# A change to a kernel

A Trainium2 kernel in raw Bass. Each change is traced through the code before it is run; then its result is given, and at the end why.

## The inputs

From the reference program:

~~~python
kernel_name = 'mk_xattn_seq_d4_seqx_r8_248a11'
~~~

The reference program's inputs, by name, type and shape:

~~~text
x: float32 [8, 128, 128]
ctx_2048: float32 [8, 128, 256]
mask_S_fk1: float32 [128]
mask_S_fk0: float32 [128]
L0_xattn_wq: float32 [128, 128]
L0_xattn_wk: float32 [256, 32]
L0_xattn_wv: float32 [256, 32]
L0_xattn_wo: float32 [128, 128]
L0_xattn_norm_w: float32 [128]
L1_xattn_Wq: float32 [128, 1024]
L1_xattn_Wk: float32 [256, 1024]
L1_xattn_Wv: float32 [256, 1024]
L1_xattn_Wo: float32 [1024, 128]
L1_xattn_bo: float32 [128]
L1_xattn_token_indices_A: int32 [2]
L1_xattn_token_indices_B: int32 [2]
L2_xattn_Wq: float32 [128, 1024]
L2_xattn_Wk: float32 [256, 1024]
L2_xattn_Wv: float32 [256, 1024]
L2_xattn_Wo: float32 [1024, 128]
L2_xattn_bo: float32 [128]
L2_xattn_token_indices_A: int32 [2]
L2_xattn_token_indices_B: int32 [2]
L3_xattn_wq: float32 [128, 128]
L3_xattn_wk: float32 [256, 32]
L3_xattn_wv: float32 [256, 32]
L3_xattn_wo: float32 [128, 128]
L3_xattn_norm_w: float32 [128]
~~~

## The kernel

This version passes the check below.

~~~python
from contextlib import ExitStack
import numpy as np
import concourse.bass as bass
from concourse import mybir
ALU = mybir.AluOpType
ACT = mybir.ActivationFunctionType
F32 = mybir.dt.float32
F32R = mybir.dt.float32r
I32 = mybir.dt.int32
P = 128
B, T, C = 8, 128, 128
S, CT = 128, 256
HEADS = 16
WIDE_D, NARROW_D = 64, 8
KV_HEADS = 4
REP = HEADS // KV_HEADS
INNER = HEADS * WIDE_D
SUPPRESS = 20.0
NARROW_SCALE = float(1.0 / np.sqrt(np.float32(NARROW_D)))
EPS = 1e-5
CC = CT // P
IC = INNER // P
BANK = 512
PAIRS = B // 2
PAIR = 2 * S
NARROW = (0, 3)
LAYER_MASKS = 2 * 2
HUGE = 3.0e38
KV_C = KV_HEADS * NARROW_D
PART = KV_HEADS * NARROW_D
STACK = 3 * PART
NQ, NO = 0, 2 * REP * STACK
NARROW_COLS = NO + 2 * C
NK, NV = 0, 2 * CC * STACK
NARROW_KV = NV + 2 * CC * KV_C
PIECE = CC * BANK
WQ, WO = 0, INNER
QO_COLS = INNER + IC * C
ROWS = [(2 * turn + p, l) for turn in range(2) for l in range(4) for p in range(2)]
JOBS = [(l, 2 * p + b) for p, l in ROWS for b in range(2)]
NJOBS = len(JOBS)
NARROW_JOBS = [n for n, (l, b) in enumerate(JOBS) if l in NARROW]
WIDE_ROWS = [(p, l) for p, l in ROWS if l not in NARROW]
NARROW_ROWS = [(p, l) for p, l in ROWS if l in NARROW]
KV_RING = 3
KD_RING = 2
PROBS_RING = 3
PROBST_RING = 3
FILLS = {
    -1: ["kn0.0"],
    0: ["vn0"], 1: ["k0.0", "kn1.0"], 2: ["k0.1", "k0.2"], 3: ["k0.3", "v0.0"], 4: ["vn1", "v0.1"],
    5: ["v0.2", "bias"], 6: ["v0.3", "k1.0"], 7: ["k1.1", "k1.2"],
    8: ["k1.3"], 9: ["v1.0"], 10: ["v1.1", "kn0.3"], 11: ["v1.2", "vn2"], 12: ["v1.3", "k2.0"], 13: ["k2.1"],
    14: ["k2.2"], 15: ["k2.3", "v2.0"], 16: ["v2.1", "k3.0"], 17: ["k3.1"], 18: ["v2.2", "k3.2"], 19: ["v2.3"],
    20: ["k3.3"], 21: ["v3.0"], 22: ["v3.1"], 23: ["v3.2", "kn1.3"],
    24: ["v3.3"], 25: ["k4.0", "kn2.0"], 26: ["k4.1", "vn3"], 27: ["k4.2"], 28: ["k4.3"], 29: ["v4.0", "kn3.0"],
    30: ["v4.1", "v4.2"], 31: ["v4.3"], 32: ["k5.0", "k5.1"], 33: ["k5.2"], 34: ["k5.3", "v5.0"], 35: ["v5.1"],
    36: ["v5.2", "v5.3"], 37: ["k6.0"], 38: ["k6.1", "k6.2"], 39: ["k6.3", "v6.0"],
    41: ["v6.1"], 43: ["kn2.3", "v6.2"], 44: ["v6.3"], 45: ["k7.0"], 46: ["k7.1"], 47: ["k7.2"], 48: ["k7.3"],
    50: ["v7.0"], 52: ["v7.1"], 53: ["kn3.3"], 54: ["v7.2"], 55: ["v7.3"],
}
FILL_ORDER = [name for t in sorted(FILLS) for name in FILLS[t]]
LAST_FILL = max(FILLS)
KN_ORDER = [name for name in FILL_ORDER if name.startswith("kn")]
def fill_bank(name):
    return FILL_ORDER.index(name) % 2
def fill_count(name):
    return FILL_ORDER.index(name) // 2 + 1
def job(n):
    return JOBS[n] if 0 <= n < NJOBS else (None, None)
def is_narrow(n):
    return 0 <= n < NJOBS and JOBS[n][0] in NARROW
def is_wide(n):
    return 0 <= n < NJOBS and JOBS[n][0] not in NARROW
def uses(n, h):
    return sum(2 if is_wide(m) else 1 for m in range(n)) + (h + 1 if is_wide(n) else 1)
def scores_bank(o):
    return "fill" if o >= LAST_FILL + 2 and o % 2 == 1 else "scores"
def previous_scores(o):
    return next((m for m in range(o - 1, -1, -1) if scores_bank(m) == scores_bank(o)), None)
def query_half(n):
    return 2 * n - 3 if n >= 2 and is_narrow(n - 1) else 2 * n - 2
def narrow_index(n):
    return NARROW_JOBS.index(n)
def build(nc, xT, ctxT, narrow_w, narrow_kv, kv_w, qo_w, small, tokens, outT):
    with ExitStack() as ctx:
        def sb(name, shape, dt=F32):
            return ctx.enter_context(nc.sbuf_tensor(name, shape, dt))
        def sem(name):
            return ctx.enter_context(nc.semaphore(name))
        def pair(name):
            return [sem(f"{name}_{i}") for i in range(2)]
        def bank(name):
            return ctx.enter_context(nc.psum_tensor(name, [P, BANK], F32))
        scores_ps = [bank(f"scores_ps{i}") for i in range(2)]
        pt_ps = [bank(f"pt_ps{i}") for i in range(2)]
        fill_ps = [bank(f"fill_ps{i}") for i in range(2)]
        v_ps, q_ps = bank("v_ps"), bank("q_ps")
        banks = {"scores": scores_ps, "fill": fill_ps}
        y_ps, ms_ps = v_ps[:, 0:T], v_ps[:, T:T + 2]
        wn = sb("wn", [P, NARROW_COLS])
        wn_hi = sb("wn_hi", [P, NARROW_KV], F32R)
        wn_lo = sb("wn_lo", [P, NARROW_KV], F32R)
        w_qo = sb("w_qo", [P, 2, QO_COLS])
        w_hi = sb("w_hi", [P, 8, PIECE], F32R)
        w_lo = sb("w_lo", [P, 8, PIECE], F32R)
        smalls = sb("smalls", [P, P + REP + 4 + 2 + 1])
        identity = smalls[:, 0:P]
        rep_mask = smalls[:, P:P + REP]
        vec = smalls[:, P + REP:P + REP + 4]
        mask = smalls[:, P + REP + 4:P + REP + 6]
        key_index = smalls[:, P + REP + 6:]
        tok_i = sb("tok_i", [P, LAYER_MASKS, 2], I32)
        tok_f = sb("tok_f", [P, LAYER_MASKS, 4])
        suppress = sb("suppress", [P, 2])
        col_bias = sb("col_bias", [P, 2, S])
        no_bias = sb("no_bias", [P, 1])
        mean_w = sb("mean_w", [P, P])
        half_power = sb("half_power", [P, 1])
        x = sb("x", [P, B, T])
        x_sq = sb("x_sq", [P, 2, T])
        rms = sb("rms", [P, 2])
        inv_rms = sb("inv_rms", [P, 2])
        c_hi = sb("c_hi", [P, PAIRS, CC, PAIR], F32R)
        c_lo = sb("c_lo", [P, PAIRS, CC, PAIR], F32R)
        kT = sb("kT", [P, KV_RING, IC, PAIR])
        v = sb("v", [P, KV_RING, 2, INNER])
        kn_raw = sb("kn_raw", [P, 2, PAIR])
        kn = sb("kn", [P, 2, PAIR], F32R)
        kd = sb("kd", [P, KD_RING, KV_HEADS, S], F32R)
        vn = sb("vn", [P, B, 2, KV_C])
        v_narrow = sb("v_narrow", [P, 2, KV_HEADS * (PART + NARROW_D)])
        qT = sb("qT", [P, IC, T])
        qn = sb("qn", [P, 2, REP, T], F32R)
        oT = sb("oT", [P, IC, T])
        probs = sb("probs", [P, PROBS_RING, 2, BANK])
        probsT = sb("probsT", [P, PROBST_RING, 2, BANK])
        negmax = sb("negmax", [P, 2, 2, 4])
        rowsum = sb("rowsum", [P, 2, 2, 4])
        inv = sb("inv", [P, 2, 2, 4])
        keys_space = [kT[:, i].rearrange("p c t -> p (c t)") for i in range(KV_RING)]
        values_space = [v[:, i].rearrange("p b i -> p (b i)") for i in range(KV_RING)]
        PIECE_SPACE = [keys_space[1], keys_space[1], keys_space[2], keys_space[2],
                       values_space[1], values_space[1], keys_space[2], keys_space[2]]
        piece_in = [PIECE_SPACE[i][:, i % 2 * PIECE:(i % 2 + 1) * PIECE] for i in range(8)]
        CONTEXT_SPACE = [values_space[0], values_space[0], values_space[2], values_space[2]]
        c_in = [CONTEXT_SPACE[p][:, p % 2 * CC * PAIR:(p % 2 + 1) * CC * PAIR].rearrange("p (c t) -> p c t", c=CC)
                for p in range(PAIRS)]
        wn_in = oT[:].rearrange("p c t -> p (c t)")[:, 0:NARROW_KV]
        scratch = qT[:].rearrange("p c t -> p (c t)")
        diagonals = scratch[:, 0:2 * 2 * S].rearrange("p (j s) -> p j s", j=4)
        hits = sb("hits", [P, 2, 2])
        only_a = sb("only_a", [P, 2])
        tokens_loaded, smalls_loaded, qo_loaded = sem("tokens_loaded"), sem("smalls_loaded"), pair("qo_loaded")
        narrow_q_loaded, narrow_o_loaded, narrow_kv_loaded = (
            pair("narrow_q_loaded"), sem("narrow_o_loaded"), sem("narrow_kv_loaded"))
        x_loaded = [sem(f"x_loaded_{p}") for p in range(2)]
        c_loaded = [sem(f"c_loaded_{p}") for p in range(PAIRS)]
        piece_loaded = [sem(f"piece_loaded_{i}") for i in range(8)]
        narrow_hi, narrow_lo, norms_folded = sem("narrow_hi"), sem("narrow_lo"), sem("norms_folded")
        piece_hi = sem("piece_hi")
        piece_lo = [sem("piece_lo_0"), sem("piece_lo_1"), sem("piece_lo_2")]
        c_rounded, c_split = sem("c_rounded"), sem("c_split")
        rest_rounded, rest_split = sem("rest_rounded"), sem("rest_split")
        ones_made, zeros_made, setup_step, diagonals_made, bias_made = (
            sem("ones_made"), sem("zeros_made"), sem("setup_step"), sem("diagonals_made"), sem("bias_made"))
        sq_ready, rms_out, rms_made = sem("sq_ready"), sem("rms_out"), sem("rms_made")
        fill_full, fill_read = pair("fill_full"), pair("fill_read")
        kn_rounded, kn_split, kd_made, vn_made = sem("kn_rounded"), sem("kn_split"), sem("kd_made"), sem("vn_made")
        q_full, q_read, ms_full = sem("q_full"), sem("q_read"), sem("ms_full")
        qn_hi_made, qn_lo_made = sem("qn_hi_made"), sem("qn_lo_made")
        scores_full, scores_read = pair("scores_full"), pair("scores_read")
        exps_made, inv_made, probs_made = pair("exps_made"), pair("inv_made"), pair("probs_made")
        pt_full, pt_read = pair("pt_full"), pair("pt_read")
        v_full, v_read = sem("v_full"), sem("v_read")
        y_full, y_read = sem("y_full"), sem("y_read")
        out_stored = sem("out_stored")
        HALVES = [(n, h) for n in range(NJOBS + 2) for h in range(2)]
        def valid(o):
            return 0 <= o < 2 * NJOBS
        def scalar_copy(o):
            return valid(o) and is_narrow(o // 2)
        block = ctx.enter_context(nc.Block())
        @block.sync
        def _(sp):
            def piece(i):
                sp.dma_start(piece_in[i], kv_w[:, i]).then_inc(piece_loaded[i], 16)
            def context(p):
                sp.dma_start(c_in[p], ctxT[:, :, p * PAIR:(p + 1) * PAIR]).then_inc(c_loaded[p], 16)
            def narrow_q(n):
                cols = slice(NQ + n * REP * STACK, NQ + (n + 1) * REP * STACK)
                sp.dma_start(wn[:, cols], narrow_w[:, cols]).then_inc(narrow_q_loaded[n], 16)
            context(0)
            narrow_q(0)
            sp.dma_start(x[:, 0:2], xT[:, 0:2 * T].rearrange("c (b t) -> c b t", b=2)).then_inc(x_loaded[0], 16)
            piece(0)
            piece(1)
            context(1)
            sp.dma_start(wn[:, NO:], narrow_w[:, NO:]).then_inc(narrow_o_loaded, 16)
            narrow_q(1)
            piece(2)
            piece(3)
            sp.dma_start(x[:, 2:], xT[:, 2 * T:].rearrange("c (b t) -> c b t", b=B - 2)).then_inc(x_loaded[1], 16)
            sp.dma_start(w_qo[:, 0], qo_w[:, 0]).then_inc(qo_loaded[0], 16)
            piece(4)
            piece(5)
            context(2)
            context(3)
            for i in range(6, 8):
                sp.wait_ge(piece_lo[0], 4)
                piece(i)
            sp.dma_start(w_qo[:, 1], qo_w[:, 1]).then_inc(qo_loaded[1], 16)
            for n in range(NJOBS):
                l, b = job(n)
                if l == 3:
                    sp.wait_ge(y_read, n + 1)
                    sp.dma_start(outT[:, b * T:(b + 1) * T], x[:, b, :]).then_inc(out_stored, 16)
            sp.wait_ge(out_stored, 16 * B)
        @block.gpsimd
        def _(pool):
            def split_context(p):
                if p > 1:
                    pool.wait_ge(c_loaded[p], 16)
                    nc.gpsimd.tensor_copy(c_hi[:, p], c_in[p]).then_inc(rest_rounded, 1)
                pool.wait_ge(rest_rounded, p)
                nc.gpsimd.tensor_tensor(c_lo[:, p], c_in[p], c_hi[:, p].bitcast(F32),
                                        ALU.subtract).then_inc(rest_split, 1)
            def split_keys(name):
                i = KN_ORDER.index(name)
                pool.wait_ge(fill_read[fill_bank(name)], fill_count(name))
                nc.gpsimd.tensor_copy(kn[0:STACK, i % 2], kn_raw[0:STACK, i % 2]).then_inc(kn_rounded, 1)
                pool.wait_ge(kn_rounded, i + 1)
                low = slice(2 * PART, STACK)
                nc.gpsimd.tensor_tensor(kn[low, i % 2], kn_raw[low, i % 2], kn[low, i % 2].bitcast(F32), ALU.subtract
                                        ).then_inc(kn_split, 1)
            def diagonal_keys(n):
                l, b = job(n)
                i, order = narrow_index(n), KN_ORDER.index(f"kn{b // 2}.{l}")
                pool.wait_ge(kn_split, order + 1)
                if i >= KD_RING:
                    pool.wait_ge(scores_full[1], 2 * NARROW_JOBS[i - KD_RING] + 2)
                keys = kn[0:STACK, order % 2, b % 2 * S:(b % 2 + 1) * S].bitcast(F32)
                shape = [STACK, KV_HEADS, S]
                nc.gpsimd.tensor_tensor(kd[0:STACK, i % KD_RING], keys.unsqueeze(1).broadcast_to(shape),
                                        rep_mask[0:STACK].unsqueeze(2).broadcast_to(shape), ALU.mult).then_inc(kd_made, 1)
            def narrow_values(n):
                l, b = job(n)
                i, name = narrow_index(n), f"vn{b // 2}"
                pool.wait_ge(fill_read[fill_bank(name)], fill_count(name))
                if i >= 2:
                    m = NARROW_JOBS[i - 2]
                    pool.wait_ge(v_full, uses(m, 1))
                place = v_narrow[:, i % 2].rearrange("p (g s) -> p g s", g=KV_HEADS)[:, :, 0:NARROW_D]
                values = vn[:, b, NARROW.index(l)].rearrange("p (g d) -> p g d", g=KV_HEADS)
                nc.gpsimd.tensor_copy(place, values).then_inc(vn_made, 1)
            def inverse_root(n):
                pool.wait_ge(rms_out, narrow_index(n) + 1)
                nc.gpsimd.tensor_tensor(inv_rms[:, n % 2:n % 2 + 1], rms[:, n % 2:n % 2 + 1], half_power[:],
                                        ALU.pow).then_inc(rms_made, 1)
            def square(n):
                l, b = job(n)
                if l == 0:
                    pool.wait_ge(x_loaded[0 if b < 2 else 1], 16)
                else:
                    pool.wait_ge(y_read, JOBS.index((2, b)) + 1)
                if narrow_index(n) >= 2:
                    pool.wait_ge(ms_full, narrow_index(n) - 1)
                nc.gpsimd.tensor_tensor(x_sq[:, n % 2, :], x[:, b, :], x[:, b, :], ALU.mult).then_inc(sq_ready, 1)
            def normalise(o, side):
                pool.wait_ge(inv_made[side], o + 1)
                p4 = probs[:, o % PROBS_RING, side, :].rearrange("p (h k) -> p h k", h=4)
                nc.gpsimd.tensor_tensor(
                    p4, p4, inv[:, o % 2, side, :].unsqueeze(2).broadcast_to([P, 4, S]), ALU.mult,
                ).then_inc(probs_made[side], 1)
            def split_piece(i):
                pool.wait_ge(piece_hi, i + 1)
                nc.gpsimd.tensor_tensor(w_lo[:, i], piece_in[i], w_hi[:, i].bitcast(F32),
                                        ALU.subtract).then_inc(piece_lo[1], 1)
            def keys_half(n):
                return {0: None, 1: None, 2: 1}.get(n, 2 * n - 4)
            def half(o):
                if valid(o):
                    normalise(o, 0)
                    normalise(o, 1)
                for n in NARROW_JOBS:
                    if o == 2 * n - 2 and n > 0:
                        inverse_root(n)
                    if o == 2 * n - 4 and n >= 2:
                        square(n)
                    if o == keys_half(n):
                        if job(n)[1] % 2 == 0:
                            split_keys(f"kn{job(n)[1] // 2}.{job(n)[0]}")
                        diagonal_keys(n)
                    if o == 2 * n:
                        narrow_values(n)
                if o in (3, 4):
                    split_piece(o + 1)
                if o == 9:
                    split_context(2)
                if o == 10:
                    split_context(3)
            nc.gpsimd.memset(half_power[:], -0.5)
            nc.gpsimd.memset(mean_w[:], 1.0 / C).then_inc(ones_made, 1)
            nc.gpsimd.memset(v_narrow[:], 0.0).then_inc(zeros_made, 1)
            pool.wait_ge(zeros_made, 1)
            square(0)
            pool.wait_ge(smalls_loaded, 16)
            diagonal_keys(0)
            inverse_root(0)
            square(1)
            diagonal_keys(1)
            split_context(1)
            for n, h in HALVES:
                half(2 * n + h)
        @block.scalar
        def _(act):
            def round_piece(i):
                act.wait_ge(piece_loaded[i], 16)
                nc.scalar.activation(w_hi[:, i], piece_in[i], ACT.Copy).then_inc(piece_hi, 1)
            def fill_out(name):
                bank, count = fill_bank(name), fill_count(name)
                source = fill_ps[bank]
                act.wait_ge(fill_full[bank], count)
                if name.startswith("kn"):
                    i = KN_ORDER.index(name)
                    if i == 0:
                        nc.scalar.activation(kn[0:STACK, 0], source[0:STACK, 0:PAIR], ACT.Copy).then_inc(kn_rounded, 1)
                        return
                    if i >= 2:
                        before = KN_ORDER[i - 2]
                        last = max(n for n, (l, b) in enumerate(JOBS) if f"kn{b // 2}.{l}" == before)
                        act.wait_ge(kd_made, narrow_index(last) + 1)
                    nc.scalar.activation(kn_raw[0:STACK, i % 2], source[0:STACK, 0:PAIR], ACT.Copy).then_inc(fill_read[bank], 1)
                    return
                if name.startswith("vn"):
                    p = int(name[2])
                    nc.scalar.activation(vn[:, 2 * p:2 * p + 2].rearrange("p b l c -> p (b l c)"),
                                         source[:, 0:2 * 2 * KV_C], ACT.Copy).then_inc(fill_read[bank], 1)
                    return
                f, m = int(name[1]), int(name[3])
                if m == 0 and f == 0 and name[0] == "v":
                    act.wait_ge(rest_split, 1)
                if m == 0 and f == 1:
                    act.wait_ge(*((piece_lo[0], 2) if name[0] == "k" else (piece_lo[1], 2)))
                if m == 0 and f == 2:
                    act.wait_ge(*((piece_lo[2], 2) if name[0] == "k" else (rest_split, 3)))
                if name[0] == "k":
                    dst = kT[:, f % KV_RING, 2 * m:2 * m + 2, :].rearrange("p c t -> p (c t)")
                else:
                    dst = v[:, f % KV_RING, m // 2, m % 2 * BANK:(m % 2 + 1) * BANK]
                nc.scalar.activation(dst, source[:], ACT.Copy).then_inc(fill_read[bank], 1)
            def wide_queries(n, h):
                if n == 4:
                    act.wait_ge(bias_made, 1)
                act.wait_ge(q_full, uses(n, h))
                nc.scalar.activation(qT[:, 4 * h:4 * h + 4, :], q_ps[:].rearrange("p (c t) -> p c t", c=4),
                                     ACT.Copy, scale=-WIDE_D ** -0.5).then_inc(q_read, 1)
            def exponentials(o, side):
                act.wait_ge(scores_read[side], o + 1)
                for q in range(4):
                    e = probs[:, o % PROBS_RING, side, q * S:(q + 1) * S]
                    last = nc.scalar.activation(e, e, ACT.Exp, scale=-1.0, bias=negmax[:, o % 2, side, q:q + 1],
                                                accum_out=rowsum[:, o % 2, side, q:q + 1])
                last.then_inc(exps_made[side], 1)
            def half(n, h):
                o = 2 * n + h
                if h == 0 and is_wide(n):
                    wide_queries(n, 1)
                if h == 1 and is_wide(n + 1):
                    wide_queries(n + 1, 0)
                for name in FILLS.get(o - 1, [])[1:]:
                    if name != "bias":
                        fill_out(name)
                if valid(o):
                    exponentials(o, 0)
                if scalar_copy(o - 2):
                    act.wait_ge(pt_full[1], o - 1)
                    nc.scalar.activation(probsT[:, (o - 2) % PROBST_RING, 1, :], pt_ps[1][:], ACT.Copy).then_inc(pt_read[1], 1)
                if valid(o):
                    exponentials(o, 1)
                for name in FILLS.get(o, [])[:1]:
                    fill_out(name)
                if o in (0, 1):
                    round_piece(o + 2)
                if 3 <= o <= 6:
                    round_piece(o + 1)
            act.dma_start(smalls[:], small).then_inc(smalls_loaded, 16)
            act.dma_start(wn_in, narrow_kv).then_inc(narrow_kv_loaded, 16)
            act.dma_start(tok_i[:].rearrange("p l t -> p (l t)"), tokens.broadcast_to([P, 2 * LAYER_MASKS])
                          ).then_inc(tokens_loaded, 16)
            act.wait_ge(narrow_kv_loaded, 16)
            nc.scalar.activation(wn_hi[:], wn_in, ACT.Copy).then_inc(narrow_hi, 1)
            act.wait_ge(c_loaded[0], 16)
            nc.scalar.activation(c_hi[:, 0], c_in[0], ACT.Copy).then_inc(c_rounded, 1)
            fill_out("kn0.0")
            round_piece(0)
            round_piece(1)
            act.wait_ge(c_loaded[1], 16)
            nc.scalar.activation(c_hi[:, 1], c_in[1], ACT.Copy).then_inc(rest_rounded, 1)
            for n, h in HALVES:
                half(n, h)
        @block.vector
        def _(dve):
            steps = [0]
            def setup(ins):
                steps[0] += 1
                ins.then_inc(setup_step, 1)
                dve.wait_ge(setup_step, steps[0])
            def norm_weights(n):
                dve.wait_ge(narrow_q_loaded[n], 16)
                wq = wn[:, NQ + n * REP * STACK:NQ + (n + 1) * REP * STACK]
                nc.vector.tensor_scalar(wq, wq, vec[:, n:n + 1], None, ALU.mult).then_inc(norms_folded, 1)
            def match_tokens():
                dve.wait_ge(tokens_loaded, 16)
                setup(nc.vector.tensor_copy(tok_f[:, :, 0:2], tok_i[:]))
                setup(nc.vector.tensor_scalar(tok_f[:, :, 2:4], tok_f[:, :, 0:2], float(S), None, ALU.add))
                setup(nc.vector.tensor_scalar(tok_f[:], tok_f[:], key_index, None, ALU.is_equal))
                setup(nc.vector.tensor_reduce(hits[:].rearrange("p l m -> p (l m)"), tok_f[:], mybir.AxisListType.X, ALU.max))
                setup(nc.vector.tensor_scalar(only_a[:], hits[:, :, 1], -1.0, 1.0, ALU.mult, ALU.add))
                setup(nc.vector.tensor_tensor(only_a[:], only_a[:], hits[:, :, 0], ALU.mult))
                for j in range(4):
                    on = hits[:, j, 1:2] if j < 2 else only_a[:, j - 2:j - 1]
                    nc.vector.tensor_scalar(diagonals[:, j, :], identity, on, None, ALU.mult).then_inc(diagonals_made, 1)
            def column_bias():
                bank = fill_bank("bias")
                setup(nc.vector.tensor_scalar(suppress[:], mask, -SUPPRESS * C, SUPPRESS * C, ALU.mult, ALU.add))
                dve.wait_ge(fill_full[bank], fill_count("bias"))
                columns = fill_ps[bank][:].rearrange("p (j s) -> p j s", j=4)
                setup(nc.vector.tensor_scalar(col_bias[:], columns[:, 0:2], suppress[:, 1:2], None, ALU.mult))
                setup(nc.vector.scalar_tensor_tensor(
                    out=col_bias[:], in0=columns[:, 2:4], scalar=suppress[:, 0:1], in1=col_bias[:],
                    op0=ALU.mult, op1=ALU.add))
                dve.sem_inc(fill_read[bank], 1)
                dve.sem_inc(bias_made, 1)
            def split_piece(i):
                dve.wait_ge(piece_hi, i + 1)
                nc.vector.tensor_tensor(w_lo[:, i], piece_in[i], w_hi[:, i].bitcast(F32),
                                        ALU.subtract).then_inc(piece_lo[0 if i < 4 else 2], 1)
            def first_keys_rest():
                dve.wait_ge(kn_rounded, 1)
                low = slice(2 * PART, STACK)
                nc.vector.tensor_tensor(kn[low, 0], fill_ps[fill_bank("kn0.0")][low, 0:PAIR], kn[low, 0].bitcast(F32),
                                        ALU.subtract).then_inc(kn_split, 1)
                dve.wait_ge(kn_split, 1)
                dve.sem_inc(fill_read[fill_bank("kn0.0")], 1)
            def mean_out(n):
                dve.wait_ge(ms_full, narrow_index(n) + 1)
                nc.vector.tensor_scalar(rms[:, n % 2:n % 2 + 1], ms_ps[:, 0:1], EPS, None, ALU.add
                                        ).then_inc(rms_out, 1)
            def narrow_queries(n):
                use = narrow_index(n) + 1
                dve.wait_ge(q_full, uses(n, 0))
                all_parts = qn[0:STACK, n % 2].rearrange("p r t -> p (r t)")
                nc.vector.tensor_scalar(all_parts, q_ps[0:STACK, :], -NARROW_SCALE, None, ALU.mult).then_inc(qn_hi_made, 1)
                dve.wait_ge(qn_hi_made, use)
                low = slice(PART, 2 * PART)
                rest = qn[low, n % 2].rearrange("p r t -> p (r t)")
                nc.vector.scalar_tensor_tensor(
                    out=rest, in0=q_ps[low, :], scalar=-NARROW_SCALE, in1=rest.bitcast(F32),
                    op0=ALU.mult, op1=ALU.subtract).then_inc(qn_lo_made, 1)
                dve.wait_ge(qn_lo_made, use)
                dve.sem_inc(q_read, 1)
            def scores_out(o, side):
                n, h = o // 2, o % 2
                l, b = job(n)
                bias = no_bias[:].broadcast_to([P, S]) if l in NARROW else col_bias[:, l - 1, :]
                scale = inv_rms[:, n % 2:n % 2 + 1] if l in NARROW else 1.0
                if l in NARROW and h == 0 and side == 0:
                    dve.wait_ge(rms_made, narrow_index(n) + 1)
                dve.wait_ge(scores_full[side], o + 1)
                for q in range(4):
                    cols = slice(q * S, (q + 1) * S)
                    last = nc.vector.tensor_tensor_reduce(
                        out=probs[:, o % PROBS_RING, side, cols], in0=banks[scores_bank(o)][side][:, cols], in1=bias, scale=scale,
                        scalar=HUGE, op0=ALU.add, op1=ALU.min, accum_out=negmax[:, o % 2, side, q:q + 1])
                last.then_inc(scores_read[side], 1)
            def inverse_sums(o, side):
                dve.wait_ge(exps_made[side], o + 1)
                nc.vector.reciprocal(inv[:, o % 2, side, :], rowsum[:, o % 2, side, :]).then_inc(inv_made[side], 1)
            def transposes_out(o, side):
                dve.wait_ge(pt_full[side], o + 1)
                nc.vector.tensor_copy(probsT[:, o % PROBST_RING, side, :], pt_ps[side][:]).then_inc(pt_read[side], 1)
            def outputs_out(n, h):
                dve.wait_ge(v_full, uses(n, h))
                if is_narrow(n):
                    nc.vector.tensor_copy(oT[:, 0, :], v_ps[:, 0:T]).then_inc(v_read, 1)
                else:
                    nc.vector.tensor_copy(oT[:, 4 * h:4 * h + 4, :], v_ps[:].rearrange("p (c q) -> p c q", c=4)
                                          ).then_inc(v_read, 1)
            def add_input(n):
                l, b = job(n)
                dve.wait_ge(y_full, n + 1)
                if l in NARROW:
                    ins = nc.vector.tensor_tensor(x[:, b, :], y_ps, x[:, b, :], ALU.add)
                else:
                    ins = nc.vector.scalar_tensor_tensor(out=x[:, b, :], in0=y_ps, scalar=vec[:, l + 1:l + 2],
                                                         in1=x[:, b, :], op0=ALU.add, op1=ALU.add)
                ins.then_inc(y_read, 1)
            def half(n, h):
                o = 2 * n + h
                if h == 1 and n >= 2:
                    add_input(n - 2)
                if h == 1 and is_narrow(n + 1):
                    mean_out(n + 1)
                if valid(o):
                    scores_out(o, 0)
                if valid(o - 1):
                    inverse_sums(o - 1, 1)
                if valid(o):
                    scores_out(o, 1)
                if valid(o - 3) and (h == 0 or is_wide(n - 1)):
                    outputs_out((o - 3) // 2, (o - 3) % 2)
                for m in NARROW_JOBS:
                    if m > 0 and query_half(m) == o - 1:
                        narrow_queries(m)
                if valid(o - 2):
                    transposes_out(o - 2, 0)
                    if not scalar_copy(o - 2):
                        transposes_out(o - 2, 1)
                if o == 0:
                    split_piece(0)
                if valid(o):
                    inverse_sums(o, 0)
                if o in (0, 1, 2):
                    split_piece(o + 1)
                if o == 3:
                    match_tokens()
                if o == 4:
                    norm_weights(1)
                if o == 5:
                    column_bias()
                if o in (6, 7):
                    split_piece(o)
            nc.vector.memset(no_bias[:], 0.0)
            dve.wait_ge(smalls_loaded, 16)
            norm_weights(0)
            dve.wait_ge(narrow_hi, 1)
            nc.vector.tensor_tensor(wn_lo[:], wn_in, wn_hi[:].bitcast(F32), ALU.subtract).then_inc(narrow_lo, 1)
            first_keys_rest()
            mean_out(0)
            narrow_queries(0)
            dve.wait_ge(c_rounded, 1)
            nc.vector.tensor_tensor(c_lo[:, 0], c_in[0], c_hi[:, 0].bitcast(F32), ALU.subtract).then_inc(c_split, 1)
            for n, h in HALVES:
                half(n, h)
        @block.tensor
        def _(pe):
            def three(out, stationary, moving):
                for n, ((a_hi, a_lo), (b_hi, b_lo)) in enumerate(zip(stationary, moving)):
                    nc.tensor.matmul(out, a_hi, b_hi, start=(n == 0), stop=False)
                    nc.tensor.matmul(out, a_lo, b_hi, start=False, stop=False)
                    last = nc.tensor.matmul(out, a_hi, b_lo, start=False, stop=(n == len(moving) - 1))
                return last
            def narrow_parts(first, cols):
                return wn_hi[:, first:first + cols], wn_lo[:, first:first + cols]
            def piece_parts(i, first, cols):
                return w_hi[:, i, first:first + cols], w_lo[:, i, first:first + cols]
            def context_split(p):
                if p == 0:
                    pe.wait_ge(c_split, 1)
                else:
                    pe.wait_ge(rest_split, p)
            def piece_split(i):
                if i < 4:
                    pe.wait_ge(piece_lo[0], i + 1)
                else:
                    pe.wait_ge(piece_lo[i // 2 - 1], i % 2 + 1)
            def project_context(name):
                bank, count = fill_bank(name), fill_count(name)
                out = fill_ps[bank]
                if count > 1:
                    pe.wait_ge(fill_read[bank], count - 1)
                if name == "kn0.0":
                    pe.wait_ge(narrow_kv_loaded, 16)
                    pe.wait_ge(c_loaded[0], 16)
                    for c in range(CC):
                        last = nc.tensor.matmul(out[0:STACK, 0:PAIR], wn_in[:, NK + c * STACK:NK + (c + 1) * STACK], c_in[0][:, c, :],
                                                start=(c == 0), stop=(c == CC - 1))
                elif name == "bias":
                    pe.wait_ge(diagonals_made, 4)
                    last = nc.tensor.matmul(out[:], mean_w[:], diagonals.rearrange("p j s -> p (j s)"), start=True, stop=True)
                elif name.startswith("kn"):
                    p, n = int(name[2]), NARROW.index(int(name[4]))
                    context_split(p)
                    pe.wait_ge(narrow_lo, 1)
                    last = three(out[0:STACK, 0:PAIR], [narrow_parts(NK + (n * CC + c) * STACK, STACK) for c in range(CC)],
                                 [(c_hi[:, p, c, :], c_lo[:, p, c, :]) for c in range(CC)])
                elif name.startswith("vn"):
                    p = int(name[2])
                    context_split(p)
                    pe.wait_ge(narrow_lo, 1)
                    for b in range(2):
                        keys = slice(b * S, (b + 1) * S)
                        last = three(out[:, b * 2 * KV_C:(b + 1) * 2 * KV_C],
                                     [(c_hi[:, p, c, keys], c_lo[:, p, c, keys]) for c in range(CC)],
                                     [narrow_parts(NV + c * 2 * KV_C, 2 * KV_C) for c in range(CC)])
                else:
                    f, m = int(name[1]), int(name[3])
                    p, l = WIDE_ROWS[f]
                    context_split(p)
                    first = 4 * (l - 1)
                    if name[0] == "k":
                        piece_split(first + m // 2)
                        for n in range(2):
                            chunk = 2 * m + n
                            last = three(out[:, n * PAIR:(n + 1) * PAIR],
                                         [piece_parts(first + chunk // 4, c * BANK + chunk % 4 * P, P)
                                          for c in range(CC)],
                                         [(c_hi[:, p, c, :], c_lo[:, p, c, :]) for c in range(CC)])
                    else:
                        b, n = m // 2, m % 2
                        piece_split(first + 2 + n)
                        keys = slice(b * S, (b + 1) * S)
                        last = three(out[:], [(c_hi[:, p, c, keys], c_lo[:, p, c, keys]) for c in range(CC)],
                                     [piece_parts(first + 2 + n, c * BANK, BANK) for c in range(CC)])
                last.then_inc(fill_full[bank], 1)
            def queries(n, h):
                l, b = job(n)
                if n > 0:
                    pe.wait_ge(q_read, uses(n, h) - 1)
                if l in NARROW:
                    if l == 0:
                        pe.wait_ge(x_loaded[0 if b < 2 else 1], 16)
                    else:
                        pe.wait_ge(y_read, JOBS.index((2, b)) + 1)
                        pe.wait_ge(norms_folded, 2)
                    for r in range(REP):
                        first = NQ + (NARROW.index(l) * REP + r) * STACK
                        last = nc.tensor.matmul(q_ps[0:STACK, r * T:(r + 1) * T], wn[:, first:first + STACK], x[:, b, :],
                                                start=True, stop=True)
                    last.then_inc(q_full, 1)
                    return
                pe.wait_ge(qo_loaded[l - 1], 16)
                pe.wait_ge(y_read, JOBS.index((l - 1, b)) + 1)
                for c in range(4):
                    first = WQ + (4 * h + c) * P
                    last = nc.tensor.matmul(q_ps[:, c * T:(c + 1) * T], w_qo[:, l - 1, first:first + P], x[:, b, :],
                                            start=True, stop=True)
                last.then_inc(q_full, 1)
            def mean_squares(n):
                pe.wait_ge(sq_ready, narrow_index(n) + 1)
                if n >= 3:
                    pe.wait_ge(v_read, uses(n - 3, 1))
                if n > 0 and is_narrow(n - 1):
                    pe.wait_ge(rms_out, narrow_index(n - 1) + 1)
                nc.tensor.matmul(ms_ps, x_sq[:, n % 2, :], mean_w[:, 0:2], start=True, stop=True).then_inc(ms_full, 1)
            def scores(n, h):
                o = 2 * n + h
                l, b = job(n)
                out, m = banks[scores_bank(o)], previous_scores(o)
                if m is None and o > 0:
                    for i in range(2):
                        pe.wait_ge(fill_read[i], len(FILL_ORDER[i::2]))
                if m is not None:
                    for side in range(2):
                        pe.wait_ge(scores_read[side], m + 1)
                if l in NARROW:
                    i = narrow_index(n)
                    pe.wait_ge(kd_made, i + 1)
                    pe.wait_ge(qn_lo_made, i + 1)
                    keys = kd[0:STACK, i % KD_RING].rearrange("p g k -> p (g k)")
                    for side in range(2):
                        nc.tensor.matmul(out[side][:], qn[0:STACK, n % 2, 2 * h + side, :], keys, start=True, stop=True
                                         ).then_inc(scores_full[side], 1)
                    return
                pe.wait_ge(q_read, uses(n, h))
                f = WIDE_ROWS.index((b // 2, l))
                for m in (2 * h, 2 * h + 1):
                    pe.wait_ge(fill_read[fill_bank(f"k{f}.{m}")], fill_count(f"k{f}.{m}"))
                for c in range(4):
                    for side in range(2):
                        rows = slice(side * WIDE_D, (side + 1) * WIDE_D)
                        last = nc.tensor.matmul(out[side][:, c * S:(c + 1) * S], qT[rows, 4 * h + c, :],
                                                kT[rows, f % KV_RING, 4 * h + c, b % 2 * S:(b % 2 + 1) * S],
                                                start=True, stop=True)
                        if c == 3:
                            last.then_inc(scores_full[side], 1)
            def transpose_probs(o):
                for side in range(2):
                    pe.wait_ge(probs_made[side], o + 1)
                    if o > 0:
                        pe.wait_ge(pt_read[side], o)
                    for q in range(4):
                        cols = slice(q * S, (q + 1) * S)
                        last = nc.tensor.transpose(pt_ps[side][:, cols], probs[:, o % PROBS_RING, side, cols], identity)
                    last.then_inc(pt_full[side], 1)
            def weighted_values(n, h):
                o = 2 * n + h
                l, b = job(n)
                if l in NARROW and h == 0:
                    return
                if n > 0:
                    pe.wait_ge(v_read, uses(n, h) - 1)
                if n > 0 and (h == 0 or l in NARROW):
                    pe.wait_ge(y_read, n)
                if is_narrow((o + 4) // 2):
                    pe.wait_ge(rms_out, narrow_index((o + 4) // 2) + 1)
                for side in range(2):
                    pe.wait_ge(pt_read[side], o + 1)
                if l in NARROW:
                    i = narrow_index(n)
                    pe.wait_ge(vn_made, i + 1)
                    for g in range(KV_HEADS):
                        for r in range(REP):
                            last = nc.tensor.matmul(v_ps[PART * r:PART * (r + 1), 0:T],
                                                    v_narrow[:, i % 2, PART * g:PART * (g + 1)],
                                                    probsT[:, (o - 1 + r // 2) % PROBST_RING, r % 2, g * T:(g + 1) * T], start=(g == 0),
                                                    stop=(g == KV_HEADS - 1))
                    last.then_inc(v_full, 1)
                    return
                f = WIDE_ROWS.index((b // 2, l))
                name = f"v{f}.{2 * (b % 2) + h}"
                pe.wait_ge(fill_read[fill_bank(name)], fill_count(name))
                for c in range(4):
                    for side in range(2):
                        head = 8 * h + 2 * c + side
                        last = nc.tensor.matmul(
                            v_ps[side * WIDE_D:(side + 1) * WIDE_D, c * T:(c + 1) * T],
                            v[:, f % KV_RING, b % 2, head * WIDE_D:(head + 1) * WIDE_D],
                            probsT[:, o % PROBST_RING, side, c * T:(c + 1) * T], start=True, stop=True)
                last.then_inc(v_full, 1)
            def output_projection(n):
                l, b = job(n)
                pe.wait_ge(v_read, uses(n, 1))
                if n == 0:
                    pe.wait_ge(narrow_o_loaded, 16)
                for c in range(1 if l in NARROW else IC):
                    if l in NARROW:
                        first = NO + NARROW.index(l) * C
                        w = wn[:, first:first + C]
                    else:
                        first = WO + c * C
                        w = w_qo[:, l - 1, first:first + C]
                    last = nc.tensor.matmul(y_ps, w, oT[:, c, :], start=(c == 0),
                                            stop=(c == (1 if l in NARROW else IC) - 1))
                last.then_inc(y_full, 1)
            def half(n, h):
                o = 2 * n + h
                if valid(o):
                    scores(n, h)
                if valid(o - 3) and is_wide((o - 3) // 2):
                    weighted_values((o - 3) // 2, (o - 3) % 2)
                if valid(o - 2):
                    transpose_probs(o - 2)
                if valid(o - 3) and is_narrow((o - 3) // 2):
                    weighted_values((o - 3) // 2, (o - 3) % 2)
                for name in FILLS.get(o, []):
                    project_context(name)
                for m in NARROW_JOBS:
                    if m > 0 and query_half(m) == o:
                        queries(m, 0)
                if is_wide(n + 1):
                    queries(n + 1, h)
                if h == 0 and is_narrow(n + 1):
                    mean_squares(n + 1)
                if h == 0 and n >= 2:
                    output_projection(n - 2)
            def warm_up(count):
                for _ in range(count):
                    nc.tensor.matmul(pt_ps[0][:, 0:T], mean_w[:], mean_w[:], start=True, stop=True)
            pe.wait_ge(ones_made, 1)
            warm_up(9)
            project_context("kn0.0")
            warm_up(2)
            pe.wait_ge(norms_folded, 1)
            queries(0, 0)
            mean_squares(0)
            warm_up(6)
            for n, h in HALVES:
                half(n, h)
def kernel(**inputs):
    from concourse import bacc
    from concourse.bass_utils import run_bass_kernel_spmd
    a = {k: np.ascontiguousarray(x) for k, x in inputs.items()}
    def chunks(w):
        return w.reshape(-1, P, w.shape[1]).transpose(1, 0, 2).reshape(P, -1)
    def narrow_keys(w):
        return chunks(np.tile(w, (1, 3)))
    def narrow_queries(w):
        w = w.reshape(C, KV_HEADS, REP, NARROW_D).transpose(0, 2, 1, 3).reshape(C, REP, PART)
        return np.tile(w, (1, 1, 3)).reshape(C, REP * STACK)
    def narrow_outputs(w):
        return w.reshape(KV_HEADS, REP, NARROW_D, C).transpose(1, 0, 2, 3).reshape(C, C)
    def pieces(w):
        return w.reshape(CC, P, 2, BANK).transpose(1, 2, 0, 3).reshape(P, 2, PIECE)
    narrow_w = np.concatenate([narrow_queries(a[f"L{l}_xattn_wq"]) for l in NARROW]
                              + [narrow_outputs(a[f"L{l}_xattn_wo"]) for l in NARROW], axis=1)
    narrow_kv = np.concatenate(
        [narrow_keys(a[f"L{l}_xattn_wk"]) for l in NARROW]
        + [chunks(np.concatenate([a[f"L{l}_xattn_wv"] for l in NARROW], axis=1))], axis=1)
    kv_w = np.concatenate([pieces(a[f"L{l}_xattn_{w}"]) for l in (1, 2) for w in ("Wk", "Wv")], axis=1)
    qo_w = np.stack([np.concatenate([chunks(a[f"L{l}_xattn_{w}"]) for w in ("Wq", "Wo")], axis=1) for l in (1, 2)],
                    axis=1)
    vectors = [a[name] for name in ("L0_xattn_norm_w", "L3_xattn_norm_w", "L1_xattn_bo", "L2_xattn_bo",
                                    "mask_S_fk1", "mask_S_fk0")]
    tokens = np.concatenate([a[f"L{l}_xattn_token_indices_{m}"] for l in (1, 2) for m in "AB"])[None, :]
    if tokens.dtype.itemsize == 8:
        tokens = tokens.view(np.int32)[:, ::2]
    row = np.arange(P)
    constants = np.concatenate([np.eye(P), row[:, None] // NARROW_D % REP == np.arange(REP)], axis=1)
    arrays = {
        "xT": a["x"].reshape(B * T, C).T,
        "ctxT": a["ctx_2048"].reshape(B * S, CC, P).transpose(2, 1, 0),
        "narrow_w": narrow_w, "narrow_kv": narrow_kv, "kv_w": kv_w, "qo_w": qo_w,
        "small": np.concatenate([constants.astype(np.float32), np.stack(vectors, axis=1),
                                 row[:, None].astype(np.float32)], axis=1),
        "tokens": tokens,
    }
    nc = bacc.Bacc("TRN2", target_bir_lowering=False, num_devices=1)
    arrays = {f"in_{k}": np.ascontiguousarray(x) for k, x in arrays.items()}
    args = [nc.dram_tensor(k, x.shape, mybir.dt.from_np(x.dtype), kind="ExternalInput").ap()
            for k, x in arrays.items()]
    args.append(nc.dram_tensor("outT", (C, B * T), F32, kind="ExternalOutput").ap())
    build(nc, *args)
    r = run_bass_kernel_spmd(nc, [arrays], core_ids=[0])
    return np.ascontiguousarray(r.results[0]["outT"].T).reshape(B, T, C)
~~~

## The check

Each version is built for the chip and then run in the instruction-level simulator with its race detector on. The run must end, and the outputs must be finite and agree with the reference within bounds. A version can fail by a data race, a semaphore race, a deadlock, NaN or inf, wrong values, a read of memory that it has not written, or a refusal by the build. The simulator fills memory that was never written with NaN and refuses most reads of bytes that still belong to an earlier tile.

## Change 1, to the kernel above

~~~diff
--- before.py
+++ after.py
@@ -174,7 +174,9 @@
         pt_full, pt_read = pair("pt_full"), pair("pt_read")
         v_full, v_read = sem("v_full"), sem("v_read")
         y_full, y_read = sem("y_full"), sem("y_read")
+        last_made = sem("last_made")
         out_stored = sem("out_stored")
+        LAST = 2 * NJOBS - 1
         HALVES = [(n, h) for n in range(NJOBS + 2) for h in range(2)]
         def valid(o):
             return 0 <= o < 2 * NJOBS
@@ -281,7 +283,8 @@
             def half(o):
                 if valid(o):
                     normalise(o, 0)
-                    normalise(o, 1)
+                    if o != LAST:
+                        normalise(o, 1)
                 for n in NARROW_JOBS:
                     if o == 2 * n - 2 and n > 0:
                         inverse_root(n)
@@ -480,10 +483,17 @@
             def transposes_out(o, side):
                 dve.wait_ge(pt_full[side], o + 1)
                 nc.vector.tensor_copy(probsT[:, o % PROBST_RING, side, :], pt_ps[side][:]).then_inc(pt_read[side], 1)
+            def normalise(o, side):
+                dve.wait_ge(inv_made[side], o + 1)
+                p4 = probs[:, o % PROBS_RING, side, :].rearrange("p (h k) -> p h k", h=4)
+                nc.vector.tensor_tensor(
+                    p4, p4, inv[:, o % 2, side, :].unsqueeze(2).broadcast_to([P, 4, S]), ALU.mult,
+                ).then_inc(last_made, 1)
             def outputs_out(n, h):
                 dve.wait_ge(v_full, uses(n, h))
                 if is_narrow(n):
-                    nc.vector.tensor_copy(oT[:, 0, :], v_ps[:, 0:T]).then_inc(v_read, 1)
+                    source = q_ps if n == NJOBS - 1 else v_ps
+                    nc.vector.tensor_copy(oT[:, 0, :], source[:, 0:T]).then_inc(v_read, 1)
                 else:
                     nc.vector.tensor_copy(oT[:, 4 * h:4 * h + 4, :], v_ps[:].rearrange("p (c q) -> p c q", c=4)
                                           ).then_inc(v_read, 1)
@@ -504,8 +514,12 @@
                     mean_out(n + 1)
                 if valid(o):
                     scores_out(o, 0)
+                if o - 1 == LAST:
+                    transposes_out(o - 2, 0)
                 if valid(o - 1):
                     inverse_sums(o - 1, 1)
+                if o - 1 == LAST:
+                    normalise(LAST, 1)
                 if valid(o):
                     scores_out(o, 1)
                 if valid(o - 3) and (h == 0 or is_wide(n - 1)):
@@ -514,7 +528,8 @@
                     if m > 0 and query_half(m) == o - 1:
                         narrow_queries(m)
                 if valid(o - 2):
-                    transposes_out(o - 2, 0)
+                    if o - 1 != LAST:
+                        transposes_out(o - 2, 0)
                     if not scalar_copy(o - 2):
                         transposes_out(o - 2, 1)
                 if o == 0:
@@ -675,9 +690,12 @@
                                                 start=True, stop=True)
                         if c == 3:
                             last.then_inc(scores_full[side], 1)
-            def transpose_probs(o):
-                for side in range(2):
-                    pe.wait_ge(probs_made[side], o + 1)
+            def transpose_probs(o, sides=range(2)):
+                for side in sides:
+                    if (o, side) == (LAST, 1):
+                        pe.wait_ge(last_made, 1)
+                    else:
+                        pe.wait_ge(probs_made[side], o + 1)
                     if o > 0:
                         pe.wait_ge(pt_read[side], o)
                     for q in range(4):
@@ -719,9 +737,27 @@
                             v[:, f % KV_RING, b % 2, head * WIDE_D:(head + 1) * WIDE_D],
                             probsT[:, o % PROBST_RING, side, c * T:(c + 1) * T], start=True, stop=True)
                 last.then_inc(v_full, 1)
+            def last_values(h):
+                n = NJOBS - 1
+                i, o = narrow_index(n), 2 * n + h
+                if h == 0:
+                    pe.wait_ge(q_read, uses(n, 0))
+                    pe.wait_ge(vn_made, i + 1)
+                for side in range(2):
+                    pe.wait_ge(pt_read[side], o + 1)
+                for g in range(KV_HEADS):
+                    for r in (2 * h, 2 * h + 1):
+                        last = nc.tensor.matmul(q_ps[PART * r:PART * (r + 1), 0:T],
+                                                v_narrow[:, i % 2, PART * g:PART * (g + 1)],
+                                                probsT[:, o % PROBST_RING, r % 2, g * T:(g + 1) * T], start=(g == 0),
+                                                stop=(g == KV_HEADS - 1))
+                if h == 1:
+                    last.then_inc(v_full, 1)
             def output_projection(n):
                 l, b = job(n)
                 pe.wait_ge(v_read, uses(n, 1))
+                if n == NJOBS - 1:
+                    pe.wait_ge(y_read, n)
                 if n == 0:
                     pe.wait_ge(narrow_o_loaded, 16)
                 for c in range(1 if l in NARROW else IC):
@@ -766,8 +802,16 @@
             queries(0, 0)
             mean_squares(0)
             warm_up(6)
-            for n, h in HALVES:
+            for n, h in HALVES[:-4]:
                 half(n, h)
+            transpose_probs(LAST - 1)
+            weighted_values(NJOBS - 2, 1)
+            transpose_probs(LAST, [0])
+            last_values(0)
+            transpose_probs(LAST, [1])
+            output_projection(NJOBS - 2)
+            last_values(1)
+            output_projection(NJOBS - 1)
 def kernel(**inputs):
     from concourse import bacc
     from concourse.bass_utils import run_bass_kernel_spmd
~~~

### Trace

1. The hunks in order.
 - Semaphore `last_made` and constant `LAST` = 2·32−1 = 63 are added.
 - Pool `half` skips `normalise(63, 1)`.
 - Vector gains `normalise`, which increments `last_made`. `outputs_out` reads `q_ps` for job 31.
 - Vector half 64 issues `transposes_out(62, 0)` first and `normalise(63, 1)` after `inverse_sums(63, 1)`. The old place of the copy is skipped when `o - 1 == LAST`.
 - `transpose_probs` takes a side list and waits on `last_made` for (63, 1).
 - `last_values(h)` writes job 31's values into `q_ps`.
 - `output_projection(31)` gains a wait `y_read >= 31`.
 - The Tensor loop stops at `HALVES[:-4]`, and a written-out tail follows.

2. Is any Tensor work lost? HALVES has 34·2 = 68 entries, so the loop now covers o = 0..63.
 - Old o=64 did `transpose_probs(62)`, `weighted_values(30, 1)` and `output_projection(30)`.
 - Old o=65 did `transpose_probs(63)`; its (31, 0) values call returned at once.
 - Old o=66 did `weighted_values(31, 1)` and `output_projection(31)`. Old o=67 did nothing.
 - FILLS ends at 55, and `query_half(31)` = 59. `is_wide(33)` and `is_narrow(33)` are false.
 - The tail has every piece once, with `last_values` in place of the (31, 1) call.

3. Who normalises probs for (63, 1), and before which read? Vector half 64 waits `exps_made[1] >= 64` inside `inverse_sums(63, 1)`, writes `inv[:, 1, 1]`, then waits `inv_made[1] >= 64`. Its tensor_tensor then rewrites `probs[:, 0, 1]`. The Trainium skill (VectorE) warns that the drain alone does not protect a same-engine read-after-write; here the semaphore wait does. Pool's `normalise(63, 0)` touches only side 0. The Tensor engine waits `last_made >= 1` before transposing side 1. `probs_made[1]` now ends at 63, and its only waiter uses values up to 63. The operands are SBUF F32 with a broadcast inner step, starting at partition 0, with one tensor shape [128, 4, 128]; Vector may take them.

4. Can `inv[:, 1, 1]` be overwritten while Pool still reads it for o=61? Scalar half 63 waits `pt_full[1] >= 62` before `exponentials(63, 1)`. That count follows `probs_made[1] >= 62`, which is Pool's reading of o=61 complete. Vector's wait on `exps_made[1] >= 64` carries it. Ordered.

5. The moved `transposes_out(62, 0)` writes `probsT` slot 62%3 = 2, side 0. Before, it followed the wait on job 30's `v_full`. The previous content is o=59, read by `weighted_values(29, 1)` on the Tensor engine at o=62. The copy waits `pt_full[0] >= 63`, incremented by a transpose issued later on that queue. The Trainium skill (TensorE) states that MATMULs complete in program order, so the reader has finished. `pt_read[0]` becomes 63 exactly once, because the old place is skipped at o=64.

6. Slot 0 for o=63 replaces o=60, which `weighted_values(30, 1)` reads. Vector half 65 waits `pt_full[0] >= 64` and Scalar half 65 waits `pt_full[1] >= 64`. Both transposes stand after `weighted_values(30, 1)` in the tail. No reader remains. The transpose into `pt_ps[0]` for 63 waits `pt_read[0] >= 63`, and side 1 waits `pt_read[1] >= 63` from Scalar half 64.

7. Is `q_ps` free when `last_values(0)` writes it? Its last use is `queries(31, 0)` at half 59, read by `narrow_queries(31)` at Vector half 60. That function increments `q_read` only after both of its `q_ps` reads are done, by the waits on `qn_hi_made` and `qn_lo_made`. `last_values(0)` waits `q_read >= uses(31, 0)`, the final count. No other engine touches that bank until job 31's `outputs_out`.

8. Operands of `last_values`: i = 15, so `v_narrow` slot 1 with `vn_made >= 16`, written at Pool half 62. For h=0, o=62, r = 0, 1 read `probsT` slot 2 sides 0, 1. For h=1, o=63, r = 2, 3 read slot 0 sides 0, 1. The old formula (63−1+r//2)%3 gives 2, 2, 0, 0, the same slots. The waits are `pt_read[side] >= 63` and then `>= 64`, for both sides.

9. Do accumulation flags clash in `q_ps`? Each r occupies partitions 32r..32r+31, one quadrant. The Trainium skill (PSUM) says groups in different quadrants of one bank are independent. `start` at g=0 clears only that quadrant, and g=1..3 accumulate. The second half begins quadrants 2 and 3 without disturbing 0 and 1. All 128 partitions are written before `v_full` rises.

10. `v_ps` and `oT`. `weighted_values(30, 1)` keeps its waits, including `y_read >= 30`. Vector half 64 copies it to `oT[:, 0]`; `output_projection(30)` waits `v_read >= uses(30, 1)` and overwrites `v_ps[:, 0:T]`. Could job 31's copy overwrite `oT` under this projection? That copy waits for the `v_full` of `last_values(1)`, issued after the projection, so in-order completion protects it. `output_projection(31)` would overwrite `y_ps` before `add_input(30)` reads it, were it not for the new `y_read >= 31`; the old wait of this kind sat in `weighted_values(31, 1)`.

11. Cycles, run by hand.
 - Tensor: transpose 62 needs `probs_made` 63 (Pool half 62, fed by Vector half 63) and `pt_read` 62 (Vector and Scalar half 63). All precede the tail.
 - Vector 64: copy (62, 0), reciprocal (63, 1), normalise, then wait for job 30's `v_full`, which needs only `y_read >= 30` from Vector half 63 and earlier counts.
 - Tensor: transpose (63, 0) needs `probs_made[0]` 64 and `pt_read[0]` 63. `last_values(0)` needs Scalar half 64's copy. Transpose (63, 1) needs `last_made`. `output_projection(30)` needs Vector half 64's output copy. All are earlier than Vector half 65.
 - Vector 65: `add_input(30)` gets `y_full` 31, then copies (63, 0), giving `pt_read[0]` 64; Scalar 65 gives `pt_read[1]` 64. `last_values(1)` runs.
 - Vector 66 copies from `q_ps`; `output_projection(31)` runs with `y_read` 31 already reached; Vector 67 adds, `y_read` 32, and sync stores job 31.
 No wait points forward.

12. Counts: `v_full` for job 31 is raised once, only at h=1, matching `uses(31, 1)`. `v_read` is raised once by Vector. `last_made` has one writer and one waiter. No SBUF or PSUM space is added.

13. Forecast: no fault was met. The riskiest new access is the reuse of `q_ps` for job 31's values, closed by `pe.wait_ge(q_read, uses(n, 0))` before the write and by `v_full` before the Vector read. The version should pass.

Verdict before the run: it passes the check (chance of passing: 95 in 100).

### Result

The version passed the check. It also gave the right result on a Trainium2 chip.

## Why change 1 passed

A near version failed with a semaphore race:

~~~text
SemaphoreRace: DVE (I-2960) increments semaphore 163:probs_made_1 from 63 to 64 and is not ordered after PE (I-6512)'s wait for it >= 63, which can be met by Pool (I-557) (incremented it to 63) and also by this update: on hardware the wait may pass after either.
~~~

From that version to this one:

~~~diff
--- before.py
+++ after.py
@@ -175,4 +175,5 @@
         v_full, v_read = sem("v_full"), sem("v_read")
         y_full, y_read = sem("y_full"), sem("y_read")
+        last_made = sem("last_made")
         out_stored = sem("out_stored")
         LAST = 2 * NJOBS - 1
@@ -488,5 +489,5 @@
                 nc.vector.tensor_tensor(
                     p4, p4, inv[:, o % 2, side, :].unsqueeze(2).broadcast_to([P, 4, S]), ALU.mult,
-                ).then_inc(probs_made[side], 1)
+                ).then_inc(last_made, 1)
             def outputs_out(n, h):
                 dve.wait_ge(v_full, uses(n, h))
@@ -692,5 +693,8 @@
             def transpose_probs(o, sides=range(2)):
                 for side in sides:
-                    pe.wait_ge(probs_made[side], o + 1)
+                    if (o, side) == (LAST, 1):
+                        pe.wait_ge(last_made, 1)
+                    else:
+                        pe.wait_ge(probs_made[side], o + 1)
                     if o > 0:
                         pe.wait_ge(pt_read[side], o)
~~~

The easiest place to break is the handover of `normalise(LAST, 1)` from Pool to Vector. The transposes for o=62 and o=63, side 1, need two different producers. The passing version has Vector do `.then_inc(last_made, 1)`, and only the (63, 1) transpose waits for it, by `pe.wait_ge(last_made, 1)`. `probs_made[1]` keeps Pool as its single writer and ends at 63.

The near version let Vector increment `probs_made[side]`. Its message names the Tensor wait for `>= 63`, met by Pool's step to 63 or by Vector's step from 63 to 64. Before that increment Vector waits on `pt_full[0]` at 63, which is side 0 of o=62. On the Tensor queue this precedes side 1's wait. `exps_made[1]` and `inv_made[1]` at 64 do not order it after that wait either, and none of these waits orders it after Pool's `normalise(62, 1)`, whose increment the wait counts. Vector's add could thus stand in for Pool's `normalise(62, 1)`, and Tensor could transpose unnormalised probabilities; that outcome was not run.

The rule comes from the message: an increment that can also meet an earlier wait must be ordered after that wait or after the increments that the wait counts. The original kernel had only Pool raising this semaphore.

The `q_ps` reuse is held by `pe.wait_ge(q_read, uses(n, 0))`.

The trace in hindsight. The forecast was right. Steps 3 and 12 decided it: `probs_made[1]` ends at 63, and `last_made` has one writer and one waiter. Neither step said that sharing the semaphore would race.

Step 10 is false where it says `output_projection(31)` "would overwrite `y_ps` before `add_input(30)` reads it, were it not for the new `y_read >= 31`". The projection also waits for job 31's `v_read`, raised in Vector half 66. `add_input(30)` stands in half 65 of the same strict FIFO, and job 31's `v_full` needs `pt_read[0]` at 64, raised later in half 65. The new wait is a second guard.

The pass settles the doubts about the `q_ps` reuse and the rewritten tail for the checker, and the result reports a correct chip run.

To carry over. When one of several increments of a counting semaphore moves to another engine, check for every earlier wait it could meet that the new increment is ordered after that wait or after the increments that the wait counts; a data dependency or a wait on the other side's transpose may not give that order.
